# A change to a kernel

A Trainium2 kernel in raw Bass. Each change is traced through the code before it is run; then its result is given, and at the end why.

## The inputs

From the reference program:

~~~python
kernel_name = 'mk_gps_d1_gnn_r8_4f7cbd'
~~~

The reference program's inputs, by name, type and shape:

~~~text
x: float32 [6250, 256]
src: int32 [100000]
dst: int32 [100000]
edge_type_16: int32 [100000]
edge_weight1: float32 [100000, 1]
L0_gnn_weight: float32 [16, 256, 256]
L0_mix_Wqkv: float32 [256, 768]
L0_mix_Wproj: float32 [256, 256]
L0_mix_bproj: float32 [256]
L0_mix_ln_g: float32 [256]
L0_mix_ln_b: float32 [256]
L0_mix_Wg1: float32 [256, 64]
L0_mix_bg1: float32 [64]
L0_mix_Wg2: float32 [64, 256]
L0_mix_bg2: float32 [256]
L0_ffn_router_w: float32 [8, 256]
L0_ffn_w1: float32 [8, 256, 256]
L0_ffn_b1: float32 [8, 256]
L0_ffn_w2: float32 [8, 256, 256]
L0_ffn_b2: float32 [8, 256]
~~~

## The kernel

This version passes the check below. Parts that the changes do not touch are left out, as marked.

~~~python
from contextlib import ExitStack
import concourse.bass as bass
from concourse import mybir
ALU = mybir.AluOpType
ACT = mybir.ActivationFunctionType
AX = mybir.AxisListType
F32 = mybir.dt.float32
F32R = mybir.dt.float32r
I32 = mybir.dt.int32
U32 = mybir.dt.uint32
P = 128
EPS = 1e-5
HI, LO = 0, 1
PASSES = ((HI, HI), (LO, HI), (HI, LO))
class Tally:
    def __init__(self, sem):
        self.sem, self.n = sem, 0
    def inc(self, instruction):
        instruction.then_inc(self.sem, 1)
        self.n = self.n + 1
    def link(self, eng, instruction):
        self.inc(instruction)
        eng.wait_ge(self.sem, self.n)
def gps_layer(nc, x, src, dst, rel, norm, Wr, Wqkv, Wproj, bproj, ln_g, ln_b, Wg1, bg1, Wg2, bg2,
              router_w, w1, b1, w2, b2, out):
    N, C = x.shape
    E = src.shape[0]
    R = Wr.shape[0]
    X = router_w.shape[0]
    G = Wg1.shape[1]
    NT = -(-N // P)
    TAIL = N - (NT - 1) * P
    NP = NT // 2
    CC = C // P
    HEAD = C // 8
    NB = P // HEAD
    EPT = 16
    SUP = 4
    WIN = P
    STEP = 32
    SHIFT = 2
    ET = NT * EPT
    ER = 112
    EB = ET // ER
    PAD_DST = -100000
    VW = P + 1
    KVW = C + CC * VW
    WC = 4
    AHEAD = 2 * X
    FAR = 1 << 19
    SLOTS = 7
    RING = 16
    assert N * 16 == E and NT == 2 * NP + 1 and ET == EB * ER and NT % SLOTS == 0 and CC == 2
    table = nc.dram_tensor("table", [NT * P * R, C], F32).ap()
    kv_d = nc.dram_tensor("kv_d", [NT, P, KVW], F32).ap()
    xt_d = nc.dram_tensor("xt_d", [NT, P, 2 * C], F32).ap()
    hg_d = nc.dram_tensor("hg_d", [NT, G, P], F32).ap()
    dsl_d = nc.dram_tensor("dsl_d", [P, ET], F32).ap()
    gnn_d = nc.dram_tensor("gnn_d", [NT * P, C], F32).ap()
    ctx = ExitStack()
    with ctx:
        def sb(name, shape, dt, where=ctx):
            return where.enter_context(nc.sbuf_tensor(name, shape, dt))
        def sem(name):
            return ctx.enter_context(nc.semaphore(name))
        xres = sb("xres", [P, NT, C], F32)
        wreg = sb("wreg", [P, 2, 4, CC, WC, C], F32R)
        raw = sb("raw", [P, 2, CC * WC * C], F32)
        stg = sb("stg", [P, RING, C], F32)
        wproj = sb("wproj", [P, 2, CC, C], F32R)
        wqc = sb("wqc", [P, 2, CC, C], F32R)
        gidx = sb("gidx", [P, ET], I32)
        dpr = sb("dpr", [P, ET], F32)
        nrm = sb("nrm", [P, ET], F32)
        ident = sb("ident", [P, P], F32)
        ones = sb("ones", [P, P], F32)
# ... lines 77 to 109 left out
        mh = sb("mh", [P, 8, C], F32R, two)
        ml = sb("ml", [P, 8, C], F32R, two)
        sel = sb("sel", [P, 8, P], F32R, two)
# ... lines 113 to 116 left out
        idxcur = sb("idxcur", [P, 2 * EPT], I32, two)
        bank = [ctx.enter_context(nc.psum_tensor(f"bank{b}", [P, 512], F32)) for b in range(8)]
# ... lines 119 to 122 left out
        lo_i = raw[:, 1, 0:ET].bitcast(I32)
# ... lines 124 to 205 left out
        idx_cur = sem("idx_cur")
# ... lines 207 to 209 left out
        sel_done = sem("sel_done")
        edge_mm = sem("edge_mm")
        edge_add = sem("edge_add")
# ... lines 213 to 226 left out
        far_idx, far_dst, far_turn, far_row, far_uniq, far_in, far_msg, far_mm, far_sum, far_st, far_ld, far_x, \
            far_init = (sem("far_" + n) for n in ("idx", "dst", "turn", "row", "uniq", "in", "msg", "mm", "sum", "st",
                                                  "ld", "x", "init"))
        k_shift_diag = sem("k_shift_diag")
        kmb_mm = sem("kmb_mm")
        ctx_done = sem("ctx_done")
        wqc_done = sem("wqc_done")
        block = ctx.enter_context(nc.Block())
        def halves(t):
            return t.bitcast(F32)
        def edge_window(q):
            first = (STEP * q - WIN // 2) % P
            return dbl[:, (P - first) % P:(P - first) % P + P]
        def window_parts(q):
            return {0: [(64, 128, -1), (0, 64, 0)], 1: [(96, 128, -1), (0, 96, 0)],
                    2: [(0, 128, 0)], 3: [(32, 64, 0), (64, 128, 0), (0, 32, 1)]}[q]
        def apart(eng):
            eng.sem_inc(waited[eng_names.index(eng.engine)], 1)
        def first_phase_over(eng):
            eng.wait_ge(gnn_mm, 8 * NT)
            eng.wait_ge(bias_in, NT)
            eng.wait_ge(kmax_up, NT)
            eng.wait_ge(hgt_cp, NT)
            eng.wait_ge(kv_cp, 2 * NT)
            for b, n in ((0, NP + 1), (1, NP)):
                eng.wait_ge(xt_st[b], 16 * n)
                eng.wait_ge(kv_st[b], 16 * n)
                eng.wait_ge(hg_st[b], 16 * n)
        def adds_before(i, s):
            parts = sum(len(window_parts(q % 4)) for q in range(s))
            if isinstance(i, int) and i == 0 and s < 2:
                return s
            return 16 * i + parts - 2
        @block.sync
        def _(sp):
            sp.wait_ge(cleared, 1)
            for a, v in ((src_r, src), (rel_r, rel), (dst_r, dst), (norm_r, norm.rearrange("e a -> (e a)"))):
                a3 = a.rearrange("p (b e) -> p b e", b=EB)
                first = (ER - SHIFT) * P
                sp.dma_start(a3[SHIFT:ER, 0, :], v[0:first].rearrange("(p e) -> p e", e=P)).then_inc(edges_in, 16)
                mid = first + (EB - 2) * ER * P
                sp.dma_start(a3[:, 1:EB - 1, :], v[first:mid].rearrange("(b p e) -> p b e", p=ER, e=P)).then_inc(edges_in, 16)
                full = (E - mid) // P
                sp.dma_start(a3[0:full, EB - 1, :], v[mid:mid + full * P].rearrange("(p e) -> p e", e=P)).then_inc(edges_in, 16)
                sp.dma_start(a3[full:full + 1, EB - 1, 0:E - mid - full * P],
                             v[mid + full * P:E].rearrange("(a e) -> a e", a=1)).then_inc(edges_in, 16)
            sp.wait_ge(cleared, 2)
# ... lines 274 to 307 left out
            def load_slots(i):
                for s in range(SLOTS):
                    if not isinstance(i, int) or i > 0:
                        sp.wait_ge(ctx_mm, SLOTS * (i - 1) + s + 1)
                    sp.dma_start(slot[:, s, :], kv_d[bass.ds(SLOTS * i + s, 1)].rearrange("a p f -> (a p) f")
                                 ).then_inc(kv_in[s], 16)
# ... lines 314 to 317 left out
            def load_pair(p, nt):
                if not isinstance(p, int) or p > 0:
                    sp.wait_ge(proj_mm, p)
                sp.dma_start(halves(xtp[:, 0:nt, :]), xt_d[bass.ds(2 * p, nt)].rearrange("a p f -> p a f")).then_inc(xtp_in, 16)
                sp.dma_start(hgp[:, 0:nt, :], hg_d[bass.ds(2 * p, nt)].rearrange("a p f -> p a f")).then_inc(xtp_in, 16)
            def store_pair(p, nt):
                sp.wait_ge(y_add, 2 * X * p + X * nt + AHEAD)
                if nt == 2:
                    sp.dma_start(out[0:NP * 2 * P].rearrange("(a p) c -> p a c", p=P)[:, bass.ds(2 * p, 2), :],
                                 xres[:, bass.ds(2 * p, 2), :]).then_inc(out_st, 16)
                else:
                    sp.dma_start(out[(NT - 1) * P:N, :], xres[0:TAIL, NT - 1, :]).then_inc(out_st, 16)
            load_pair(0, 2)
            load_pair(1, 2)
# ... lines 332 to 340 left out
        def _(pool):
            pool.memset(ident[:], 0.0).then_inc(consts, 1)
            pool.memset(ones[:], 1.0).then_inc(consts, 1)
            pool.wait_ge(consts, 2)
            pool.affine_select(out=ident[:], in_=ident[:], compare_op=ALU.not_equal, fill=1.0, base=0,
                               pattern=[[-1, P]], channel_multiplier=1).then_inc(consts, 1)
            pool.iota(smallu[:, 0, :].bitcast(I32), pattern=[[1, X]], base=0, channel_multiplier=0).then_inc(consts, 1)
            pool.iota(raw[:, 0, 0:2 * P].bitcast(I32), pattern=[[0, 2], [1, P]], base=0,
                      channel_multiplier=0).then_inc(consts, 1)
            pool.iota(lo_i, pattern=[[STEP, ET // SUP], [0, SUP]], base=-WIN // 2,
                      channel_multiplier=0).then_inc(consts, 1)
            pool.wait_ge(consts, 6)
            pool.tensor_copy(iota8[:], smallu[:, 0, :].bitcast(I32)).then_inc(consts, 1)
            pool.tensor_copy(dbl[:], raw[:, 0, 0:2 * P].bitcast(I32)).then_inc(consts, 1)
            pool.dma_start(bpb[:], bproj.rearrange("(a c) -> a c", a=1).to_broadcast([P, C])).then_inc(bp_in, 16)
            pool.memset(half, -0.5).then_inc(consts, 1)
            pool.wait_ge(consts, 9)
            pool.wait_ge(cleared, 2)
            pool.wait_ge(bp_in, 16)
            pc = Tally(pool_chain)
            def load_x(i):
                pool.dma_start(xres[:, bass.ds(2 * i, 2), :],
                               x[0:NP * 2 * P].rearrange("(a p) c -> p a c", p=P)[:, bass.ds(2 * i, 2), :]
                               ).then_inc(x_in, 16)
            def load_tail():
                pool.dma_start(xres[0:TAIL, NT - 1, :], x[(NT - 1) * P:N, :]).then_inc(x_in, 16)
            def roots(k, i, b):
                pool.wait_ge(var_ready, k + 1)
                if not isinstance(i, int) or i > 0:
                    pool.wait_ge(hg_pre, k - 1)
                apart(pool)
                pc.link(pool, pool.tensor_scalar(ve[:, 0:1], mv[:, b, 1:2], EPS, None, ALU.add))
                pool.tensor_tensor(rstd[:, b:b + 1], ve[:, 0:1], half[:, 0:1], ALU.pow).then_inc(rstd_ready, 1)
                pool.wait_ge(rstd_ready, k + 1)
# ... lines 375 to 381 left out
                pool.tensor_tensor(xres[:, bass.ds(k, 1), :].rearrange("p a c -> p (a c)"),
                                   xres[:, bass.ds(k, 1), :].rearrange("p a c -> p (a c)"), bpb[:],
                                   ALU.add).then_inc(bias_in, 1)
            load_x(0)
            pool.wait_ge(x_in, 16)
# ... lines 387 to 411 left out
            with pool.If(far > 0):
# ... lines 413 to 416 left out
                pool.affine_select(out=f_low, in_=f_low, compare_op=ALU.is_gt, fill=0.0, base=0,
                                   pattern=[[-1, P]], channel_multiplier=1).then_inc(far_init, 1)
                pool.dma_start(f_dsl, dsl_d).then_inc(far_ld, 16)
                with pool.Fori(0, NT) as k:
# ... lines 421 to 423 left out
                with pool.Fori(0, ET) as t:
                    pool.tensor_copy(f_i[:, 0:1], gidx[:, bass.ds(t, 1)]).then_inc(far_idx, 1)
                    pool.wait_ge(far_idx, t + 1)
                    apart(pool)
                    pool.indirect_dma_start(stg[:, 0, :], None, table,
                                            bass.IndirectOffsetOnAxis(ap=f_i[:, 0:1], axis=0),
                                            bounds_check=NT * P * R - 1, oob_is_err=False).then_inc(far_in, 16)
                    pool.wait_ge(far_dst, t + 1)
                    apart(pool)
                    pool.indirect_dma_start(stg[:, 1, :], None, gnn_d,
                                            bass.IndirectOffsetOnAxis(ap=f_i[:, 1:2], axis=0),
                                            bounds_check=NT * P - 1, oob_is_err=False).then_inc(far_in, 16)
                    pool.wait_ge(far_sum, t + 1)
                    apart(pool)
                    pool.indirect_dma_start(gnn_d, bass.IndirectOffsetOnAxis(ap=f_i[:, 2:3], axis=0),
                                            stg[:, 2, :], None,
                                            bounds_check=NT * P - 1, oob_is_err=False).then_inc(far_st, 16)
                    pool.wait_ge(far_st, 16 * t + 16)
                with pool.Fori(0, NT) as k:
                    pool.dma_start(stg[:, 3:4, :], gnn_d.rearrange("(k p) c -> p k c", p=P)[:, bass.ds(k, 1), :]
                                   ).then_inc(far_ld, 16)
                    pool.wait_ge(far_x, k + 1)
            def gathers(i, groups):
                for s in range(groups):
                    if s % 4 == 0:
                        for g in range(4):
                            if not isinstance(i, int) or i > 0:
                                pool.wait_ge(gath[g], 64 * (2 * i - 1 + s // 4))
                        pool.tensor_copy(idxcur[:, s * SUP:(s + 4) * SUP],
                                         gidx[:, bass.ds((8 * i + s) * SUP, 4 * SUP)]).then_inc(idx_cur, 1)
                        pool.wait_ge(idx_cur, 2 * i + s // 4 + 1)
                    if s >= 4 or not isinstance(i, int) or i > 0:
                        pool.wait_ge(msg_lo, SUP * (8 * i + s - 3))
                        apart(pool)
                    for j in range(SUP):
                        pool.indirect_dma_start(
                            stg[:, (s % 4) * SUP + j, :], None, table,
                            bass.IndirectOffsetOnAxis(ap=idxcur[:, s * SUP + j:s * SUP + j + 1], axis=0),
                            bounds_check=NT * P * R - 1, oob_is_err=False).then_inc(gath[s % 4], 16)
                    if s == 0 and not (isinstance(i, int) and i < 2):
                        roots2(i - 2, 2)
            def roots2(p, nt):
                pool.wait_ge(var2_ready, 2 * p + nt)
                apart(pool)
                pc.link(pool, pool.tensor_scalar(ve[:, 0:nt], mv[:, 0:nt, 1], EPS, None, ALU.add))
                pool.tensor_tensor(rstd[:, 0:nt], ve[:, 0:nt], half[:, 0:nt], ALU.pow).then_inc(rstd2_ready, 1)
            gathers(0, 8)
            base = pc.n
            gathers(1, 8)
            with pool.Fori(2, NP) as i:
                pc.n = base + i - 2
                gathers(i, 8)
            pc.n = base + NP - 2
            gathers(NP, 4)
            roots2(NP - 1, 2)
            roots2(NP, 1)
        @block.scalar
        def _(act):
            chunks = [Wr[WC * n:WC * n + WC] for n in range(4)] + \
                     [w[WC * n:WC * n + WC] for w in (w1, w2) for n in range(2)]
            def load_chunk(n):
                for c in range(CC):
                    act.dma_start(raw[:, n % 2, :].rearrange("p (c r o) -> p c r o", c=CC, r=WC)[:, c],
                                  chunks[n].rearrange("r (c p) o -> p c r o", p=P)[:, c]).then_inc(raw_in[n % 2], 16)
            def split_hi(n):
                act.wait_ge(raw_in[n % 2], 32 * (n // 2 + 1))
                act.copy(wreg[:, HI, n % 4].rearrange("p c r o -> p (c r o)"), raw[:, n % 2, :]).then_inc(w_hi, 1)
# ... lines 491 to 495 left out
            act.wait_ge(setup_pe, 3)
            act.copy(nrm[:, 0:4 * ER], bank[4][:, 0:4 * ER]).then_inc(setup_act, 1)
            act.copy(nrm[:, 4 * ER:ET], bank[5][:, 0:ET - 4 * ER]).then_inc(setup_act, 1)
            act.wait_ge(mixw_in, 64)
            act.copy(wkvg[:, HI, :, 0:2 * C], wkv_raw[:]).then_inc(setup_act, 1)
# ... lines 501 to 509 left out
            def table_out(k, j):
                if j % 4 == 0:
                    if not isinstance(k, int) or k > 0:
                        act.wait_ge(tbl_st[j // 4], 16 * k)
                act.wait_ge(gnn_mm, 8 * k + j + 1)
                act.copy(stage[:, j // 4, (j % 4) * 512:(j % 4 + 1) * 512], bank[3 + j % 4][:]).then_inc(tbl_act, 1)
            def xt_high(k, i, b):
                act.wait_ge(xt_psum, k + 1)
                if not isinstance(i, int) or i > 0:
                    act.wait_ge(gnn_mm, 8 * k - 8)
                    act.wait_ge(xt_st[b], 16 * i)
                act.copy(xt[b][:, HI].rearrange("p c n -> p (c n)"), bank[0][:, 0:C]).then_inc(xt_hi, 1)
# ... lines 522 to 555 left out
            def exps(i):
                for s in range(SLOTS):
                    act.wait_ge(k_shift, SLOTS * i + s + 1)
                    act.activation(slot[:, s, 0:C], slot[:, s, 0:C], ACT.Exp).then_inc(k_exp, 1)
            with act.Fori(0, NT // SLOTS) as i:
# ... lines 561 to 564 left out
            def msgs(i, s, first):
                S = 8 * i + s
                act.wait_ge(gath[s % 4], 64 * (2 * i + s // 4 + 1))
                if s >= 2 or not first:
                    act.wait_ge(edge_mm, S - 1)
                for j in range(SUP):
                    act.activation(mh[:, (s % 2) * SUP + j, :], stg[:, (s % 4) * SUP + j, :], ACT.Copy,
                                   scale=nrm[:, bass.ds(SUP * S + j, 1)]).then_inc(msg_hi, 1)
            def cols2(t, n):
                return t.rearrange("p (c n) -> p c n", c=CC)[:, :, 0:n]
            def GATE(p, nt):
                act.wait_ge(gate_mm, p + 1)
                for c in range(CC):
                    act.activation(gate[:, c * 256:c * 256 + nt * P], bank[5][:, c * 256:c * 256 + nt * P], ACT.Tanh,
                                   bias=bg2h[:, c:c + 1], scale=0.5).then_inc(gate_act, 1)
                act.wait_ge(og_dve, p + 1)
                act.copy(og[:, HI, :, 0:nt * P], cols2(ogf, nt * P)).then_inc(og_hi, 1)
            def TURN(p, nt):
                act.wait_ge(tt_mm, p + 1)
                act.copy(tt[:, HI, :, 0:nt * P], cols2(bank[5][:], nt * P)).then_inc(tt_hi, 1)
            def LOGIT(p, nt):
                act.wait_ge(gap_dve, p + 1)
                act.activation(th[:, 0:nt], dlt[:, 0:nt], ACT.Tanh, scale=0.5).then_inc(gap_act, 1)
            def COMBT(p, nt):
                act.wait_ge(ct_mm, p + 1)
                act.copy(ct[:, 0:nt * P], bank[6][0:X, 0:nt * P]).then_inc(ct_act, 1)
            def LAYER1(p, nt, e):
                T = X * p + e
# ... lines 593 to 599 left out
                                   ACT.Gelu, bias=b1c[:, 2 * e + c:2 * e + c + 1]).then_inc(h_act, 1)
                act.wait_ge(h_act, 2 * T + 2)
                if e >= 2:
                    act.wait_ge(y_mm, T - 1)
                act.copy(ht[e % 2][:, HI, :, 0:nt * P], cols2(hf[e % 2], nt * P)).then_inc(h_hi, 1)
            def slot_of(i, s, groups, p1, n1, p2, n2):
                if s < groups:
                    msgs(i, s, isinstance(i, int) and i == 0)
                in_slot(s, p1, n1, p2, n2, GATE=GATE, TURN=TURN, LOGIT=LOGIT, COMBT=COMBT, LAYER1=LAYER1)
            run(act, slot_of, NP)
        @block.vector
        def _(dve):
            ch = Tally(dve_chain)
            dve.sem_inc(y_add, AHEAD)
            dve.memset(src_r, 0)
            dve.memset(rel_r, 0)
            dve.memset(dst_r, PAD_DST)
            dve.memset(norm_r, 0.0).then_inc(cleared, 1)
            dve.memset(vrow[:], 0.0)
            dve.memset(xres[96:P, NT - 1, :], 0.0)
            for b in range(2):
                for c in range(CC):
# ... lines 622 to 625 left out
            ch.inc(dve.scalar_tensor_tensor(out=erow[:, 0, :], in0=src_r, scalar=float(R), in1=rel_r,
                                            op0=ALU.mult, op1=ALU.add))
            ch.inc(dve.tensor_copy(erow[:, 1, :], dst_r))
            dve.wait_ge(setup_pe, 1)
            ch.inc(dve.tensor_copy(gidx[:, 0:4 * ER], bank[0][:, 0:4 * ER]))
            ch.inc(dve.tensor_copy(gidx[:, 4 * ER:ET], bank[1][:, 0:ET - 4 * ER]))
            dve.wait_ge(consts, 8)
            dve.wait_ge(setup_pe, 2)
            ch.inc(dve.tensor_tensor(dpr[:, 0:4 * ER], bank[2][:, 0:4 * ER], lo_i[:, 0:4 * ER], ALU.subtract))
            ch.link(dve, dve.tensor_tensor(dpr[:, 4 * ER:ET], bank[3][:, 0:ET - 4 * ER], lo_i[:, 4 * ER:ET], ALU.subtract))
            ch.link(dve, dve.tensor_scalar(mask, dpr[:], 0.0, None, ALU.is_lt))
            ch.link(dve, dve.scalar_tensor_tensor(out=mask, in0=dpr[:], scalar=PAD_DST / 2.0, in1=mask,
                                                  op0=ALU.is_gt, op1=ALU.mult))
# ... lines 639 to 667 left out
            def split_lo(n):
                dve.wait_ge(w_hi, n + 1)
                dve.tensor_tensor(wreg[:, LO, n % 4].rearrange("p c r o -> p (c r o)"), raw[:, n % 2, :],
                                  halves(wreg[:, HI, n % 4].rearrange("p c r o -> p (c r o)")),
                                  ALU.subtract).then_inc(w_lo, 1)
# ... lines 673 to 688 left out
            def table_out(k, j):
                if j % 4 == 1:
                    if not isinstance(k, int) or k > 0:
                        dve.wait_ge(tbl_st[j // 4], 16 * k)
                dve.wait_ge(gnn_mm, 8 * k + j + 1)
                dve.tensor_copy(stage[:, j // 4, (j % 4) * 512:(j % 4 + 1) * 512], bank[3 + j % 4][:]).then_inc(tbl_dve, 1)
            def xt_low(k, b):
                dve.wait_ge(xt_hi, k + 1)
                dve.tensor_tensor(xt[b][:, LO].rearrange("p c n -> p (c n)"), bank[0][:, 0:C],
                                  halves(xt[b][:, HI].rearrange("p c n -> p (c n)")), ALU.subtract).then_inc(xt_lo, 1)
            def tile_dve(k, i, b, rows, nxt):
# ... lines 700 to 703 left out
                dve.scalar_tensor_tensor(out=hgn[:, 0, :], in0=bank[2][:, 0:G], scalar=s2[:, b:b + 1], in1=g1b[:],
                                         op0=ALU.mult, op1=ALU.add).then_inc(hg_pre, 1)
                if nxt:
                    layer_norm(*nxt)
# ... lines 708 to 738 left out
            def shifts(i):
                for s in range(SLOTS):
                    dve.wait_ge(kv_in[s], 16 * i + 16)
                    dve.tensor_tensor(slot[:, s, 0:C], slot[:, s, 0:C], kmb[:], ALU.subtract).then_inc(k_shift, 1)
# ... lines 743 to 760 left out
            with dve.If(far > 0):
# ... lines 762 to 764 left out
                with dve.Fori(0, ET) as t:
# ... lines 766 to 768 left out
                    dve.tensor_copy(f_i[:, 1:2], dcol).then_inc(far_dst, 1)
                    dve.tensor_scalar(f_turn, ones[:], dcol, None, ALU.mult).then_inc(far_turn, 1)
                    dve.wait_ge(far_row, t + 1)
                    fch.link(dve, dve.tensor_scalar(f_same, bank[6][:, 0:P], dcol, None, ALU.is_equal))
                    fch.link(dve, dve.tensor_tensor(f_turn, f_same, f_low, ALU.mult))
                    fch.link(dve, dve.tensor_reduce(f_dup, f_turn, AX.X, ALU.add))
                    dve.scalar_tensor_tensor(out=f_i[:, 2:3], in0=f_dup, scalar=float(FAR), in1=dcol,
                                             op0=ALU.mult, op1=ALU.add).then_inc(far_uniq, 1)
                    dve.wait_ge(far_in, 32 * t + 32)
                    dve.tensor_scalar(stg[:, 3, :], stg[:, 0, :], nrm[:, bass.ds(t, 1)], None,
                                      ALU.mult).then_inc(far_msg, 1)
                    dve.wait_ge(far_mm, t + 1)
                    dve.wait_ge(far_uniq, t + 1)
                    dve.tensor_tensor(stg[:, 2, :], bank[7][:, 0:C], stg[:, 1, :], ALU.add).then_inc(far_sum, 1)
                with dve.Fori(0, NT) as k:
                    dve.wait_ge(far_ld, 16 * k + 16 * (NT + 2))
                    xk = xres[:, bass.ds(k, 1), :]
                    dve.tensor_tensor(xk, xk, stg[:, 3:4, :], ALU.add).then_inc(far_x, 1)
            with dve.Else():
                dve.sem_inc(dve_chain, 3 * ET)
            ch.n = ch.n + 3 * ET
            def msgs(i, s, first):
                S = 8 * i + s
                if s >= 2 or not first:
                    dve.wait_ge(edge_mm, S - 1)
                for j in range(SUP):
                    dve.tensor_scalar(sel[:, (s % 2) * SUP + j, :], edge_window(s % 4), dpr[:, bass.ds(SUP * S + j, 1)],
                                      None, ALU.is_equal).then_inc(sel_done, 1)
                for j in range(SUP):
                    m = (s % 2) * SUP + j
                    dve.wait_ge(msg_hi, SUP * S + j + 1)
                    dve.scalar_tensor_tensor(out=ml[:, m, :], in0=stg[:, (s % 4) * SUP + j, :],
                                             scalar=nrm[:, bass.ds(SUP * S + j, 1)], in1=halves(mh[:, m, :]),
                                             op0=ALU.mult, op1=ALU.subtract).then_inc(msg_lo, 1)
            def adds(i, s):
                dve.wait_ge(edge_mm, 8 * i + s + 1)
                if not (isinstance(i, int) and i == 0 and s == 0):
                    dve.wait_ge(edge_add, adds_before(i, s))
                for a, b, t in window_parts(s % 4):
                    if isinstance(i, int) and not 0 <= 2 * i + s // 4 + t < NT:
                        continue
                    k = 2 * i + s // 4 + t
                    xk = xres[a:b, bass.ds(k, 1), :].rearrange("p a c -> p (a c)")
                    dve.tensor_tensor(xk, bank[s % 2][a:b, 0:C], xk, ALU.add).then_inc(edge_add, 1)
            def cols2(t, n):
                return t.rearrange("p (c n) -> p c n", c=CC)[:, :, 0:n]
            def GATE(p, nt):
                n = nt * P
                dve.wait_ge(gate_act, 2 * p + 2)
                dve.wait_ge(out_mm, p + 1)
                dve.scalar_tensor_tensor(out=cols2(ogf, n), in0=cols2(gate, n), scalar=1.0,
                                         in1=cols2(bank[4][:], n), op0=ALU.add, op1=ALU.mult).then_inc(og_dve, 1)
            def GATE_LOW(p, nt):
                dve.wait_ge(og_hi, p + 1)
                dve.tensor_tensor(og[:, LO, :, 0:nt * P], cols2(ogf, nt * P),
                                  halves(og[:, HI, :, 0:nt * P]), ALU.subtract).then_inc(og_lo, 1)
            def STATS(p, nt):
                xp = xres[:, bass.ds(2 * p, nt), :]
                dve.wait_ge(proj_mm, p + 1)
                ch.link(dve, dve.tensor_tensor(xp, bank[4][:].rearrange("p (a c) -> p a c", a=2)[:, 0:nt], xp, ALU.add))
                apart(dve)
                for a in range(nt):
                    ch.inc(dve.bn_stats(stats[:, a, :], xres[:, bass.ds(2 * p + a, 1), :].rearrange("p a c -> p (a c)")))
                dve.wait_ge(dve_chain, ch.n)
                apart(dve)
                for a in range(nt):
                    dve.bn_aggr(mv[:, a, :], stats[:, a, :]).then_inc(var2_ready, 1)
            def NORM(p, nt):
                dve.wait_ge(rstd2_ready, p + 1)
                for a in range(nt):
                    dve.tensor_scalar(tn[:, a, :], xres[:, bass.ds(2 * p + a, 1), :].rearrange("p a c -> p (a c)"),
                                      mv[:, a, 0:1], rstd[:, a:a + 1], ALU.subtract, ALU.mult).then_inc(tn_dve, 1)
            def TURN_LOW(p, nt):
                dve.wait_ge(tt_hi, p + 1)
                dve.tensor_tensor(tt[:, LO, :, 0:nt * P], cols2(bank[5][:], nt * P),
                                  halves(tt[:, HI, :, 0:nt * P]), ALU.subtract).then_inc(tt_lo, 1)
            def LOGIT(p, nt):
                dve.wait_ge(logit_mm, p + 1)
                ch.link(dve, dve.tensor_copy(lg[:, 0:nt], bank[4][:, 0:nt * X].rearrange("p (a e) -> p a e", a=nt)))
                apart(dve)
                for a in range(nt):
                    ch.inc(dve.max(top[:, a, :], lg[:, a, :]))
                dve.wait_ge(dve_chain, ch.n)
                apart(dve)
                dve.tensor_tensor(dlt[:, 0:nt], top[:, 0:nt, 0], top[:, 0:nt, 1], ALU.subtract).then_inc(gap_dve, 1)
                for a in range(nt):
                    ch.inc(dve.max_index(smallu[:, a, :], top[:, a, :], lg[:, a, :]))
            def COMB(p, nt):
# ... lines 857 to 866 left out
                dve.wait_ge(y_add, 2 * X * p + AHEAD)
                dve.tensor_tensor(comb[:, 0:nt], cb2[:, 0:nt], lg[:, 0:nt], ALU.add).then_inc(comb_dve, 1)
                xp = xres[:, bass.ds(2 * p, nt), :]
                dve.tensor_tensor(xp, xp, tn[:, 0:nt], ALU.add).then_inc(acc_dve, 1)
            def BIAS2(p, nt):
                dve.wait_ge(b2_mm, p + 1)
                dve.wait_ge(acc_dve, p + 1)
                xp = xres[:, bass.ds(2 * p, nt), :]
                dve.tensor_tensor(xp, bank[7][:].rearrange("p (a c) -> p a c", a=2)[:, 0:nt], xp,
                                  ALU.add).then_inc(b2_add, 1)
            def LOW(p, nt, e):
                n = nt * P
                dve.wait_ge(h_hi, X * p + e + 1)
                dve.tensor_tensor(ht[e % 2][:, LO, :, 0:n], cols2(hf[e % 2], n),
                                  halves(ht[e % 2][:, HI, :, 0:n]), ALU.subtract).then_inc(h_lo, 1)
            def ADD(p, nt, e):
                dve.wait_ge(y_mm, X * p + e + 1)
                if e == 0:
                    dve.wait_ge(b2_add, p + 1)
                else:
                    dve.wait_ge(y_add, 2 * X * p + nt * e + AHEAD)
                for a in range(nt):
                    xk = xres[:, bass.ds(2 * p + a, 1), :].rearrange("p a c -> p (a c)")
                    dve.scalar_tensor_tensor(out=xk, in0=bank[6 + e % 2][:, a * C:(a + 1) * C],
                                             scalar=comb[:, a, e:e + 1], in1=xk, op0=ALU.mult,
                                             op1=ALU.add).then_inc(y_add, 1)
            def slot_of(i, s, groups, p1, n1, p2, n2):
                if not isinstance(i, int) and s == 0:
                    ch.n = ch.base + CHAIN2 * (i - 2)
                if s < groups:
                    msgs(i, s, isinstance(i, int) and i == 0)
                if s == 0 and not (isinstance(i, int) and i == 0):
                    if groups:
                        adds(i - 1, 7)
                elif 0 < s <= groups:
                    adds(i, s - 1)
                in_slot(s, p1, n1, p2, n2, GATE=GATE, GATE_LOW=GATE_LOW, STATS=STATS, NORM=NORM, TURN_LOW=TURN_LOW,
                        LOGIT=LOGIT, COMB=COMB, BIAS2=BIAS2, LOW=LOW, ADD=ADD)
            def before_loop():
                ch.base = ch.n
            def after_loop():
                ch.n = ch.base + CHAIN2 * (NP - 2)
            run(dve, slot_of, NP, before_loop, after_loop)
        @block.tensor
        def _(pe):
            pe.wait_ge(consts, 8)
            for a, (rows, at, need) in enumerate(((erow[:, 0, :], 0, 1), (erow[:, 1, :], 2, 2), (norm_r, 4, 2))):
                pe.wait_ge(dve_chain, need)
                for j in range(EB):
                    mm = pe.transpose(bank[at + j // 4][:, (j % 4) * ER:(j % 4 + 1) * ER],
                                      rows[:, j * P:(j + 1) * P], ident[0:ER, 0:ER])
                mm.then_inc(setup_pe, 1)
            pe.wait_ge(mixw_in, 64)
# ... lines 920 to 931 left out
            for c in range(CC):
                pe.matmul(bank[5][:, 0:G], lnbb[:, c, :], wg1_raw[:, c, :], start=(c == 0), stop=False)
            pe.matmul(bank[5][:, 0:G], ones[0:1, :], bg1r, start=False, stop=True)
            pe.matmul(bank[5][0:1, G:G + 1], cnt, ones[:, 0:1], start=True, stop=True).then_inc(setup_pe, 1)
            def three(dst, stat, mov, k0=0, chunks=CC):
                n = 0
                for c in range(chunks):
                    for a, b in PASSES:
                        mm = pe.matmul(dst, stat(a, c), mov(b, c), start=(n == 0), stop=(n == 3 * chunks - 1))
                        n += 1
                return mm
            def turn(k, b):
                pe.wait_ge(xn_ready, k + 1)
                if not isinstance(k, int) or k > 0:
                    pe.wait_ge(xt_lo, k)
                for c in range(CC):
                    mm = pe.transpose(bank[0][:, c * P:(c + 1) * P], xn[b][:, c * P:(c + 1) * P], ident[:])
                mm.then_inc(xt_psum, 1)
            def relations(k, b, j):
                if j % 2 == 0:
                    if j >= 4 or not isinstance(k, int) or k > 0:
                        pe.wait_ge(tbl_act, 4 * k + j // 2 - 1)
                else:
                    if j >= 4 or not isinstance(k, int) or k > 0:
                        pe.wait_ge(tbl_dve, 4 * k + (j - 3) // 2)
                w = 2 * (j % 2)
                three(bank[3 + j % 4][:], lambda a, c: xt[b][:, a, c, :],
                      lambda h, c: wreg[:, h, j // 2, c, w:w + 2, :].rearrange("p r o -> p (r o)")).then_inc(gnn_mm, 1)
# ... lines 960 to 984 left out
            with pe.Fori(1, NP) as i:
                tile_pe(2 * i, i, 0, (2 * i + 1, 1))
                tile_pe(2 * i + 1, i, 1, (2 * i + 2, 0))
            tile_pe(NT - 1, NP, 0, None)
            pe.wait_ge(kmax_up, NT)
            for c in range(CC):
# ... lines 991 to 993 left out
            pe.matmul(bank[1][:, 0:C], ones[:], dg[:], start=True, stop=True).then_inc(kmb_mm, 1)
            def contexts(i, first, last):
                for s in range(SLOTS):
                    pe.wait_ge(k_exp, SLOTS * i + s + 1)
                    rows = TAIL if last and s == SLOTS - 1 else P
                    for c in range(CC):
                        mm = pe.matmul(bank[2 + c][:, 0:VW], slot[0:rows, s, c * P:(c + 1) * P],
                                       slot[0:rows, s, C + c * VW:C + (c + 1) * VW],
                                       start=(first and s == 0), stop=(last and s == SLOTS - 1))
                    mm.then_inc(ctx_mm, 1)
            contexts(0, True, False)
            with pe.Fori(1, NT // SLOTS - 1) as i:
                contexts(i, False, False)
            contexts(NT // SLOTS - 1, False, True)
            pe.wait_ge(ctx_done, CC * NB)
            for d in range(CC):
                for c in range(CC):
                    mm = pe.matmul(bank[4][:, d * C + c * P:d * C + (c + 1) * P], wqt[:, c, d * P:(d + 1) * P],
                                   ctxbd[:, c, :], start=True, stop=True)
            mm.then_inc(setup_pe, 1)
            def edges(i, s, first):
                S = 8 * i + s
                if s >= 2 or not first:
                    pe.wait_ge(edge_add, adds_before(i, s - 1) if s >= 1 else adds_before(i - 1, 7))
                pe.wait_ge(sel_done, SUP * S + SUP)
                for j in range(SUP):
                    m = (s % 2) * SUP + j
                    pe.wait_ge(msg_lo, SUP * S + j + 1)
                    pe.matmul(bank[s % 2][:, 0:C], sel[:, m, :], mh[:, m, :], start=(j == 0), stop=False)
                    mm = pe.matmul(bank[s % 2][:, 0:C], sel[:, m, :], ml[:, m, :], start=False, stop=(j == SUP - 1))
                mm.then_inc(edge_mm, 1)
            def OUT(p, nt):
                n = nt * P
                pe.wait_ge(xtp_in, 32 * p + 32)
                if not isinstance(p, int) or p > 0:
                    pe.wait_ge(gap_dve, p)
                    pe.wait_ge(tt_lo, p)
                for v in range(CC):
                    mm = three(bank[4][:, v * 256:v * 256 + n], lambda a, c: wqc[:, a, c, v * P:(v + 1) * P],
                               lambda h, c: xtp[:, 0:nt, h * C + c * P:h * C + (c + 1) * P])
                mm.then_inc(out_mm, 1)
                for v in range(CC):
                    mm = pe.matmul(bank[5][:, v * 256:v * 256 + n], wg2[:, v * P:(v + 1) * P],
                                   hgp[:, 0:nt, :].rearrange("p a n -> p (a n)"), start=True, stop=True)
                mm.then_inc(gate_mm, 1)
            def PROJ(p, nt):
                pe.wait_ge(og_lo, p + 1)
                for a in range(nt):
                    mm = three(bank[4][:, a * C:(a + 1) * C], lambda h, c: og[:, h, c, a * P:(a + 1) * P],
                               lambda h, c: wproj[:, h, c, :])
                mm.then_inc(proj_mm, 1)
            def TURN(p, nt):
                pe.wait_ge(tn_dve, 2 * p + nt)
                for a in range(nt):
                    for c in range(CC):
                        mm = pe.transpose(bank[5][:, c * 256 + a * P:c * 256 + (a + 1) * P],
                                          tn[:, a, c * P:(c + 1) * P], ident[:])
                mm.then_inc(tt_mm, 1)
            def LOGIT(p, nt):
                pe.wait_ge(tt_lo, p + 1)
                for a in range(nt):
                    for m in range(2 * CC):
                        h, c = m // CC, m % CC
                        mm = pe.matmul(bank[4][:, a * X:(a + 1) * X], halves(tt[:, h, c, a * P:(a + 1) * P]),
                                       rwt[:, c, :], start=(m == 0), stop=(m == 2 * CC - 1))
                mm.then_inc(logit_mm, 1)
            def COMBT(p, nt):
                pe.wait_ge(comb_dve, p + 1)
                for a in range(nt):
                    mm = pe.transpose(bank[6][0:X, a * P:(a + 1) * P], comb[:, a, :], ident[:])
                mm.then_inc(ct_mm, 1)
            def BIAS2(p, nt):
                pe.wait_ge(ct_act, p + 1)
                for a in range(nt):
                    mm = pe.matmul(bank[7][:, a * C:(a + 1) * C], ct[:, a * P:(a + 1) * P], b2s[:],
                                   start=True, stop=True)
                mm.then_inc(b2_mm, 1)
            def LAYER1(p, nt, e):
                n = nt * P
                if e == 0:
                    pe.wait_ge(y_add, 2 * X * p + AHEAD)
                    pe.wait_ge(tt_lo, p + 1)
                else:
                    if e >= 2:
                        pe.wait_ge(h_act, 2 * (X * p + e) - 2)
# ... lines 1079 to 1083 left out
            def LAYER2(p, nt, e):
                pe.wait_ge(h_lo, X * p + e + 1)
                if e >= 2:
                    pe.wait_ge(y_add, 2 * X * p + nt * (e - 1) + AHEAD)
                elif e == 1:
                    pe.wait_ge(b2_add, p + 1)
                for a in range(nt):
                    mm = three(bank[6 + e % 2][:, a * C:(a + 1) * C], lambda h, c: ht[e % 2][:, h, c, a * P:(a + 1) * P],
                               lambda h, c: wreg[:, h, 2 + e // WC, c, e % WC, :])
                mm.then_inc(y_mm, 1)
            def slot_of(i, s, groups, p1, n1, p2, n2):
                in_slot(s, p1, n1, p2, n2, OUT=OUT, PROJ=PROJ, TURN=TURN, LOGIT=LOGIT, COMBT=COMBT, BIAS2=BIAS2,
                        LAYER1=LAYER1, LAYER2=LAYER2)
                if s < groups:
                    edges(i, s, isinstance(i, int) and i == 0)
            pe.wait_ge(dve_chain, FLAG_READY)
            far = pe.value_load(flag[0:1, 0:1], min_val=0, max_val=NT * P * R)
            with pe.If(far > 0):
                with pe.Fori(0, ET) as t:
                    pe.wait_ge(far_turn, t + 1)
                    pe.transpose(bank[6][:, 0:P], f_turn, ident[:]).then_inc(far_row, 1)
                    pe.wait_ge(far_msg, t + 1)
                    pe.matmul(bank[7][:, 0:C], f_same, stg[:, 3, :], start=True, stop=True).then_inc(far_mm, 1)
            pe.wait_ge(wqc_done, 1)
            run(pe, slot_of, NP)
EDGE_PREP = 13
WG1_READY = EDGE_PREP + 7
FLAG_READY = WG1_READY + 2
MIXW_READY = FLAG_READY + 3
CHAIN2 = 15
SLOTS_OF_PAIR = (
    ("-COMB", "-LAYER1 0", "-COMBT", "-LOW 0", "-LAYER1 1", "-BIAS2", "-LOW 1"),
    ("-LAYER2 0", "-LAYER1 2", "+OUT", "-ADD 0", "-LOW 2"),
    ("-LAYER2 1", "-LAYER1 3", "+GATE", "-LAYER2 2", "-ADD 1", "+GATE_LOW", "-LOW 3"),
# ... lines 1118 to 1120 left out
    ("+TURN", "-LAYER2 7", "+TURN_LOW", "-ADD 7"),
    ("+LOGIT",),
)
def in_slot(s, p1, n1, p2, n2, **steps):
    for entry in SLOTS_OF_PAIR[s]:
        name, *expert = entry[1:].split()
        p, nt = (p1, n1) if entry[0] == "+" else (p2, n2)
        if nt and name in steps:
            steps[name](p, nt, *map(int, expert))
def run(eng, slot_of, pairs, before_loop=None, after_loop=None):
    for s in range(8):
        slot_of(0, s, 8, None, 0, None, 0)
    for s in range(8):
        slot_of(1, s, 8, 0, 2, None, 0)
    if before_loop:
        before_loop()
    with eng.Fori(2, pairs) as i:
        for s in range(8):
            slot_of(i, s, 8, i - 1, 2, i - 2, 2)
    if after_loop:
        after_loop()
    for s in range(8):
        slot_of(pairs, s, 4, pairs - 1, 2, pairs - 2, 2)
    for s in range(8):
        slot_of(pairs + 1, s, 0, pairs, 1, pairs - 1, 2)
    for s in range(8):
        slot_of(pairs + 2, s, 0, None, 0, pairs, 1)
_INS = ['x', 'src', 'dst', 'edge_type_16', 'edge_weight1', 'L0_gnn_weight', 'L0_mix_Wqkv', 'L0_mix_Wproj',
        'L0_mix_bproj', 'L0_mix_ln_g', 'L0_mix_ln_b', 'L0_mix_Wg1', 'L0_mix_bg1', 'L0_mix_Wg2', 'L0_mix_bg2',
        'L0_ffn_router_w', 'L0_ffn_w1', 'L0_ffn_b1', 'L0_ffn_w2', 'L0_ffn_b2']
def kernel(**inputs):
    import numpy as _np
    import concourse.bacc as _bacc
    from concourse import mybir as _mybir
    from concourse.bass_utils import run_bass_kernel_spmd as _run
    nc = _bacc.Bacc("TRN2", target_bir_lowering=False, num_devices=1, dynamic_dma_scratch_size=8192)
    arrays, args = {}, []
    for name in _INS:
        a = _np.ascontiguousarray(inputs[name])
        arrays[f"in_{name}"] = a
        args.append(nc.dram_tensor(f"in_{name}", a.shape, _mybir.dt.from_np(a.dtype), kind="ExternalInput").ap())
    args.append(nc.dram_tensor("out_x", inputs["x"].shape, _mybir.dt.float32, kind="ExternalOutput").ap())
    gps_layer(nc, *args)
    r = _run(nc, [arrays], core_ids=[0])
    return r.results[0]["out_x"]
~~~

## The check

Each version is built for the chip and then run in the instruction-level simulator with its race detector on. The run must end, and the outputs must be finite and agree with the reference within bounds. A version can fail by a data race, a semaphore race, a deadlock, NaN or inf, wrong values, a read of memory that it has not written, or a refusal by the build. The simulator fills memory that was never written with NaN and refuses most reads of bytes that still belong to an earlier tile.

## Change 1, to the kernel above

~~~diff
--- before.py
+++ after.py
@@ -37,11 +37,12 @@
     EPT = 16
     SUP = 4
     WIN = P
-    STEP = 32
-    SHIFT = 2
-    ET = NT * EPT
-    ER = 112
-    EB = ET // ER
+    STEP = 64
+    SHIFT = 4
+    TAIL_GROUPS = EPT // SUP + 1
+    ER = 99
+    EB = 8
+    ET = ER * EB
     PAD_DST = -100000
     VW = P + 1
     KVW = C + CC * VW
@@ -50,7 +51,8 @@
     FAR = 1 << 19
     SLOTS = 7
     RING = 16
-    assert N * 16 == E and NT == 2 * NP + 1 and ET == EB * ER and NT % SLOTS == 0 and CC == 2
+    assert N * EPT == E and NT == 2 * NP + 1 and NT % SLOTS == 0 and CC == 2
+    assert -(-E // P) + SHIFT <= (8 * NP + TAIL_GROUPS) * SUP <= ET and 4 * EB * P == RING * C
     table = nc.dram_tensor("table", [NT * P * R, C], F32).ap()
     kv_d = nc.dram_tensor("kv_d", [NT, P, KVW], F32).ap()
     xt_d = nc.dram_tensor("xt_d", [NT, P, 2 * C], F32).ap()
@@ -238,8 +240,7 @@
             first = (STEP * q - WIN // 2) % P
             return dbl[:, (P - first) % P:(P - first) % P + P]
         def window_parts(q):
-            return {0: [(64, 128, -1), (0, 64, 0)], 1: [(96, 128, -1), (0, 96, 0)],
-                    2: [(0, 128, 0)], 3: [(32, 64, 0), (64, 128, 0), (0, 32, 1)]}[q]
+            return [(0, 128, 0)] if q else [(64, 128, -1), (0, 64, 0)]
         def apart(eng):
             eng.sem_inc(waited[eng_names.index(eng.engine)], 1)
         def first_phase_over(eng):
@@ -252,11 +253,8 @@
                 eng.wait_ge(xt_st[b], 16 * n)
                 eng.wait_ge(kv_st[b], 16 * n)
                 eng.wait_ge(hg_st[b], 16 * n)
-        def adds_before(i, s):
-            parts = sum(len(window_parts(q % 4)) for q in range(s))
-            if isinstance(i, int) and i == 0 and s < 2:
-                return s
-            return 16 * i + parts - 2
+        def adds_before(i, u):
+            return 6 * i + 3 * (u // 2) + 2 * (u % 2) - 1
         @block.sync
         def _(sp):
             sp.wait_ge(cleared, 1)
@@ -347,7 +345,7 @@
             pool.iota(smallu[:, 0, :].bitcast(I32), pattern=[[1, X]], base=0, channel_multiplier=0).then_inc(consts, 1)
             pool.iota(raw[:, 0, 0:2 * P].bitcast(I32), pattern=[[0, 2], [1, P]], base=0,
                       channel_multiplier=0).then_inc(consts, 1)
-            pool.iota(lo_i, pattern=[[STEP, ET // SUP], [0, SUP]], base=-WIN // 2,
+            pool.iota(lo_i, pattern=[[STEP, ET // (2 * SUP)], [0, 2 * SUP]], base=-WIN // 2,
                       channel_multiplier=0).then_inc(consts, 1)
             pool.wait_ge(consts, 6)
             pool.tensor_copy(iota8[:], smallu[:, 0, :].bitcast(I32)).then_inc(consts, 1)
@@ -449,8 +447,9 @@
                         for g in range(4):
                             if not isinstance(i, int) or i > 0:
                                 pool.wait_ge(gath[g], 64 * (2 * i - 1 + s // 4))
-                        pool.tensor_copy(idxcur[:, s * SUP:(s + 4) * SUP],
-                                         gidx[:, bass.ds((8 * i + s) * SUP, 4 * SUP)]).then_inc(idx_cur, 1)
+                        n = min(4, groups - s) * SUP
+                        pool.tensor_copy(idxcur[:, s * SUP:s * SUP + n],
+                                         gidx[:, bass.ds((8 * i + s) * SUP, n)]).then_inc(idx_cur, 1)
                         pool.wait_ge(idx_cur, 2 * i + s // 4 + 1)
                     if s >= 4 or not isinstance(i, int) or i > 0:
                         pool.wait_ge(msg_lo, SUP * (8 * i + s - 3))
@@ -474,7 +473,7 @@
                 pc.n = base + i - 2
                 gathers(i, 8)
             pc.n = base + NP - 2
-            gathers(NP, 4)
+            gathers(NP, TAIL_GROUPS)
             roots2(NP - 1, 2)
             roots2(NP, 1)
         @block.scalar
@@ -606,7 +605,7 @@
                 if s < groups:
                     msgs(i, s, isinstance(i, int) and i == 0)
                 in_slot(s, p1, n1, p2, n2, GATE=GATE, TURN=TURN, LOGIT=LOGIT, COMBT=COMBT, LAYER1=LAYER1)
-            run(act, slot_of, NP)
+            run(act, slot_of, NP, TAIL_GROUPS)
         @block.vector
         def _(dve):
             ch = Tally(dve_chain)
@@ -791,25 +790,25 @@
                 S = 8 * i + s
                 if s >= 2 or not first:
                     dve.wait_ge(edge_mm, S - 1)
-                for j in range(SUP):
-                    dve.tensor_scalar(sel[:, (s % 2) * SUP + j, :], edge_window(s % 4), dpr[:, bass.ds(SUP * S + j, 1)],
-                                      None, ALU.is_equal).then_inc(sel_done, 1)
+                dve.tensor_tensor(sel[:, (s % 2) * SUP:(s % 2 + 1) * SUP, :],
+                                  edge_window(s // 2 % 2).unsqueeze(1).to_broadcast([P, SUP, P]),
+                                  dpr[:, bass.ds(SUP * S, SUP)].unsqueeze(2).to_broadcast([P, SUP, P]),
+                                  ALU.is_equal).then_inc(sel_done, 1)
                 for j in range(SUP):
                     m = (s % 2) * SUP + j
                     dve.wait_ge(msg_hi, SUP * S + j + 1)
                     dve.scalar_tensor_tensor(out=ml[:, m, :], in0=stg[:, (s % 4) * SUP + j, :],
                                              scalar=nrm[:, bass.ds(SUP * S + j, 1)], in1=halves(mh[:, m, :]),
                                              op0=ALU.mult, op1=ALU.subtract).then_inc(msg_lo, 1)
-            def adds(i, s):
-                dve.wait_ge(edge_mm, 8 * i + s + 1)
-                if not (isinstance(i, int) and i == 0 and s == 0):
-                    dve.wait_ge(edge_add, adds_before(i, s))
-                for a, b, t in window_parts(s % 4):
-                    if isinstance(i, int) and not 0 <= 2 * i + s // 4 + t < NT:
+            def adds(i, u):
+                dve.wait_ge(edge_mm, 8 * i + min(2 * u + 2, TAIL_GROUPS if isinstance(i, int) and i == NP else 8))
+                if not (isinstance(i, int) and i == 0 and u == 0):
+                    dve.wait_ge(edge_add, adds_before(i, u))
+                for a, b, t in window_parts(u % 2):
+                    if isinstance(i, int) and not 0 <= 2 * i + u // 2 + t < NT:
                         continue
-                    k = 2 * i + s // 4 + t
-                    xk = xres[a:b, bass.ds(k, 1), :].rearrange("p a c -> p (a c)")
-                    dve.tensor_tensor(xk, bank[s % 2][a:b, 0:C], xk, ALU.add).then_inc(edge_add, 1)
+                    xk = xres[a:b, bass.ds(2 * i + u // 2 + t, 1), :].rearrange("p a c -> p (a c)")
+                    dve.tensor_tensor(xk, bank[u % 2][a:b, 0:C], xk, ALU.add).then_inc(edge_add, 1)
             def cols2(t, n):
                 return t.rearrange("p (c n) -> p c n", c=CC)[:, :, 0:n]
             def GATE(p, nt):
@@ -895,18 +894,17 @@
                     ch.n = ch.base + CHAIN2 * (i - 2)
                 if s < groups:
                     msgs(i, s, isinstance(i, int) and i == 0)
-                if s == 0 and not (isinstance(i, int) and i == 0):
-                    if groups:
-                        adds(i - 1, 7)
-                elif 0 < s <= groups:
-                    adds(i, s - 1)
+                if s == 0 and groups and not (isinstance(i, int) and i == 0):
+                    adds(i - 1, 3)
+                elif 0 < s <= groups and (s % 2 == 0 or s == groups):
+                    adds(i, (s - 1) // 2)
                 in_slot(s, p1, n1, p2, n2, GATE=GATE, GATE_LOW=GATE_LOW, STATS=STATS, NORM=NORM, TURN_LOW=TURN_LOW,
                         LOGIT=LOGIT, COMB=COMB, BIAS2=BIAS2, LOW=LOW, ADD=ADD)
             def before_loop():
                 ch.base = ch.n
             def after_loop():
                 ch.n = ch.base + CHAIN2 * (NP - 2)
-            run(dve, slot_of, NP, before_loop, after_loop)
+            run(dve, slot_of, NP, TAIL_GROUPS, before_loop, after_loop)
         @block.tensor
         def _(pe):
             pe.wait_ge(consts, 8)
@@ -1011,16 +1009,18 @@
                     mm = pe.matmul(bank[4][:, d * C + c * P:d * C + (c + 1) * P], wqt[:, c, d * P:(d + 1) * P],
                                    ctxbd[:, c, :], start=True, stop=True)
             mm.then_inc(setup_pe, 1)
-            def edges(i, s, first):
+            def edges(i, s, groups, first):
                 S = 8 * i + s
-                if s >= 2 or not first:
-                    pe.wait_ge(edge_add, adds_before(i, s - 1) if s >= 1 else adds_before(i - 1, 7))
-                pe.wait_ge(sel_done, SUP * S + SUP)
+                u = s // 2
+                if s % 2 == 0 and (u >= 2 or not first):
+                    pe.wait_ge(edge_add, adds_before(i, u - 1) if u else adds_before(i - 1, 3))
+                pe.wait_ge(sel_done, S + 1)
                 for j in range(SUP):
                     m = (s % 2) * SUP + j
                     pe.wait_ge(msg_lo, SUP * S + j + 1)
-                    pe.matmul(bank[s % 2][:, 0:C], sel[:, m, :], mh[:, m, :], start=(j == 0), stop=False)
-                    mm = pe.matmul(bank[s % 2][:, 0:C], sel[:, m, :], ml[:, m, :], start=False, stop=(j == SUP - 1))
+                    pe.matmul(bank[u % 2][:, 0:C], sel[:, m, :], mh[:, m, :], start=(s % 2 == 0 and j == 0), stop=False)
+                    mm = pe.matmul(bank[u % 2][:, 0:C], sel[:, m, :], ml[:, m, :], start=False,
+                                   stop=(j == SUP - 1 and (s % 2 == 1 or s == groups - 1)))
                 mm.then_inc(edge_mm, 1)
             def OUT(p, nt):
                 n = nt * P
@@ -1095,7 +1095,7 @@
                 in_slot(s, p1, n1, p2, n2, OUT=OUT, PROJ=PROJ, TURN=TURN, LOGIT=LOGIT, COMBT=COMBT, BIAS2=BIAS2,
                         LAYER1=LAYER1, LAYER2=LAYER2)
                 if s < groups:
-                    edges(i, s, isinstance(i, int) and i == 0)
+                    edges(i, s, groups, isinstance(i, int) and i == 0)
             pe.wait_ge(dve_chain, FLAG_READY)
             far = pe.value_load(flag[0:1, 0:1], min_val=0, max_val=NT * P * R)
             with pe.If(far > 0):
@@ -1105,7 +1105,7 @@
                     pe.wait_ge(far_msg, t + 1)
                     pe.matmul(bank[7][:, 0:C], f_same, stg[:, 3, :], start=True, stop=True).then_inc(far_mm, 1)
             pe.wait_ge(wqc_done, 1)
-            run(pe, slot_of, NP)
+            run(pe, slot_of, NP, TAIL_GROUPS)
 EDGE_PREP = 13
 WG1_READY = EDGE_PREP + 7
 FLAG_READY = WG1_READY + 2
@@ -1127,7 +1127,7 @@
         p, nt = (p1, n1) if entry[0] == "+" else (p2, n2)
         if nt and name in steps:
             steps[name](p, nt, *map(int, expert))
-def run(eng, slot_of, pairs, before_loop=None, after_loop=None):
+def run(eng, slot_of, pairs, tail_groups, before_loop=None, after_loop=None):
     for s in range(8):
         slot_of(0, s, 8, None, 0, None, 0)
     for s in range(8):
@@ -1140,7 +1140,7 @@
     if after_loop:
         after_loop()
     for s in range(8):
-        slot_of(pairs, s, 4, pairs - 1, 2, pairs - 2, 2)
+        slot_of(pairs, s, tail_groups, pairs - 1, 2, pairs - 2, 2)
     for s in range(8):
         slot_of(pairs + 1, s, 0, pairs, 1, pairs - 1, 2)
     for s in range(8):
~~~

### Trace

1. Hunks in order.
- Constants: STEP 64, SHIFT 4, TAIL_GROUPS 5, ER 99, EB 8, ET 792, and two asserts. These touch `gidx`, `dpr`, `nrm`, `dsl_d` and the staging views.
- `window_parts` and `adds_before` are rewritten for units of two groups. `lo_i` steps every 8 columns.
- `gathers`: the `idxcur` copy is clipped, and the tail has 5 groups.
- ACT `run` takes the tail count.
- DVE `msgs`: one broadcast `tensor_tensor` makes four `sel` planes, with `sel_done` +1.
- `adds` goes by unit, on `bank[u % 2]`. `slot_of` re-times the adds.
- PE `edges` accumulates two groups into one bank. `run` gains `tail_groups`.

2. Sizes. The old assert gave ET = 16·NT = EB·112, so NT = 7·EB, and NT is odd. CC = 2 gives C = 256, so `4 * EB * P == RING * C` is 4096 = 4096. With old EB = 7, NT = 49 and NP = 24. The second assert then reads ceil(E/128) + 4 <= (192+5)·4 = 788 <= 792. N is at most 6272, so E/128 is at most 784, and 788 holds. Other old EB values would not fit: EB = 5 gives NT = 35, which the asserts would also pass, while EB = 9 would need ET 1008 and overflow the two setup banks.

3. Edge loads. first = 95·128 and mid = (95 + 6·99)·128 = 689·128. For NT = 49, full is at most 784 − 689 = 95, so row `full:full + 1` stays below 99. Column t = b·99 + p holds edge group t − 4. The four leading columns and the trailing ones keep the memset values: src 0, dst −100000, norm 0.

4. Setup transposes. Each output is [128, 99] at offset (j%4)·99, and four of them end at column 396 < 512. `ET - 4 * ER` = 396, equal to columns 0:396 of the second bank. The operands are plain F32 from 99 partitions with `ident[0:ER, 0:ER]`, so the odd count has no half-word issue. `lo_i` has 99·8 = 792 values. The definitions of `erow`, `mask` and the staging views are left out and are not guessed at. `gidx`, `dpr` and `nrm` grow 32 bytes each.

5. Does the window select the right node? Unit u holds edge groups 8u−4 to 8u+3, about nodes 64u−32 to 64u+32, and lo = 64u−64. For even u, first = 64 and the slice is `dbl[:, 64:192]`, so plane column n matches dpr = (n+64)%128. Then dst mod 128 = n, with n >= 64 in the previous tile. That is `[(64, 128, -1), (0, 64, 0)]`. For odd u the slice is `dbl[:, 0:128]`, dst = 128k + n, and the part is the whole tile. The slack falls from 48 nodes to 32 each side, but out-of-window edges go to the `far > 0` branch, whose loops over the columns take their trip counts from ET on Pool, DVE and PE; the `dve_chain` compensation is also `3 * ET`. A narrower slack is therefore a matter of speed in the printed lines.

6. The new `tensor_tensor`. Output `sel[:, 4 planes, :]` is [128,4,128]. in0 repeats the 128 window values with a zero middle step, and in1 repeats each of four `dpr` columns with a zero inner step. Both inputs start at partition 0, so there is no split of quadrants. Integers this small compare exactly in fp32. `dbl` and `dpr` were written in setup. The producer still writes the F32R tile. Legal operands, as far as is printed.

7. `sel` handshake. DVE increments once per group after `wait_ge(edge_mm, S - 1)`, which says group S−2 is consumed, so planes of parity s%2 are free. PE waits `sel_done >= S + 1`. For S = 0 that is 1, for S = 9 it is 10, for the last S = 196 it is 197. The counts match.

8. `adds_before`. Actual increments are (0,0): 1, (0,1): 1, (0,2): 2, (0,3): 1, then 6 per i. The formula gives (0,1) 1, (0,2) 2, (0,3) 4, (1,0) 5, (1,1) 7, (2,0) 11. All agree; (0,0) would be −1 and is skipped. The tail, i = 24: u = 0 gives 2, u = 1 gives 1, u = 2 writes tile 48 and skips tile 49. No later printed wait needs the missing count.

9. Can PE overwrite a bank that DVE still reads? Unit u reuses the bank of unit u−2. For u = 2 PE waits `adds_before(i, 1)`, which covers unit 0. For u = 1 it waits `adds_before(i, 0)`, which covers (i−1,3). For u = 0 it waits `adds_before(i - 1, 3)`, which covers (i−1,2). The odd group of a unit adds no wait and only continues the same bank. In the other direction, adds wait `edge_mm` 8i+2u+2, the end of the unit, or 8·24+5 for the last. DVE and PE are kept off one bank together.

10. Accumulation. `start` is true only for s even and j = 0. The Trainium skill's PSUM page says such a matmul clears the written bits of its bank and quadrants; the second group runs without it and adds. The steps between two groups in printed lines use banks 4 to 7; LAYER1's bank is left out. The single-group tail unit starts at s = 4 and stops through `s == groups - 1`.

11. Timing of adds. With groups = 8 they run at s = 2, 4, 6 for u = 0, 1, 2, and u = 3 at the next s = 0. With groups = 5 they run at s = 2, 4 and then s = 5, (5−1)//2 = 2. i = 0, s = 0 does none; groups = 0 does none. Nothing is dropped, (23,3) included, at s = 0 of the tail.

12. Has STATS lost an ordering? Slot 3 formerly had an add whose `edge_add` wait covered the adds of slot 2; now slot 3 has none. STATS of p = i−1 reads tile 2i−1, last written by adds(i,0) in slot 2. It waits `proj_mm`, PROJ waits `og_lo`, and GATE_LOW increments that in slot 2 after waiting `og_hi`, which ACT raises only after GATE's `og_dve`. GATE follows adds(i,0) on DVE, and that queue is strict FIFO. The read is behind the write whichever omitted slot holds STATS. For p = 24, several waits on `dve_chain` lie between as well.

13. Deadlock? PE edges(i,2u+2) needs adds(u−1), issued by DVE in slot 2u after msgs, whose `edge_mm` need is only S−1. DVE adds(i,u) in slot 2u+2 need edges(i,2u+1), at the end of PE's slot 2u+1, and PE's in_slot work there depends on earlier DVE slots. Edges(i,2) needs adds(i−1,3), issued in DVE slot 0. No cycle is seen.

14. Tail gathers. At s = 4, n = 4, `idxcur[:, 16:20]` takes `gidx` columns 784:788, inside 792. `idx_cur` reaches 50 = 2·24+1+1. `msg_lo` must reach 4·193, which DVE's msgs(24,0) supplies. ACT waits `gath[0]` at 64·50, and slot 0 has had 50 uses. `roots2(23)` follows on Pool and is delayed only by that slot-0 message.

15. Weighing. Every count closes for the first, middle and last trips. The riskiest access is STATS reading `xres`, closed by `pe.wait_ge(og_lo, p + 1)` behind `proj_mm`; next is the broadcast `tensor_tensor`. The remaining doubt lies in the left-out views sized by EB and ER. The forecast is a pass.

Verdict before the run: it passes the check (chance of passing: 85 in 100).

### Result

The version passed the check.

## Why change 1 passed

A near version deadlocked:

~~~text
DeadlockException: Deadlock detected!
simulate(): machine quiescent with 44 timeline(s) still parked — deadlock:
  core 0 I-1194: parked on SemWait { wait: SyncWait { sync_type: semaphore, id: 130, ant_name: Some("var2_ready"), wait_mode: sem_ge_imm, wait_value: Some(49), wait_reg: None }, receive_overhead_ns: 8 }
  core 0 I-2064: parked on SemWait { wait: SyncWait { sync_type: semaphore, id: 184, ant_name: Some("ct_mm"), wait_mode: sem_ge_imm, wait_value: Some(24), wait_reg: None }, receive_overhead_ns: 8 }
[cut]
~~~

From that version to this one:

~~~diff
--- before.py
+++ after.py
@@ -897,5 +897,5 @@
                 if s == 0 and groups and not (isinstance(i, int) and i == 0):
                     adds(i - 1, 3)
-                elif s % 2 == 0 and 0 < s <= groups or s == groups:
+                elif 0 < s <= groups and (s % 2 == 0 or s == groups):
                     adds(i, (s - 1) // 2)
                 in_slot(s, p1, n1, p2, n2, GATE=GATE, GATE_LOW=GATE_LOW, STATS=STATS, NORM=NORM, TURN_LOW=TURN_LOW,
~~~

The easiest place to break is DVE's `slot_of` in the two drain rounds, where `groups` is 0. `elif 0 < s <= groups and (s % 2 == 0 or s == groups)` puts the bound over both alternatives, so with `groups` 0 no add is issued.

The near version's `s % 2 == 0 and 0 < s <= groups or s == groups` binds as `(...) or s == groups`. At i = 25, s = 0 the `if` fails because `groups` is 0, and `0 == 0` then calls `adds(25, -1)`. Its first line waits for `edge_mm` at 8·25 + min(0, 8) = 200. The PE increments it once per group, 8·24 + 5 = 197 times in all, so DVE stops.

The printed waits follow. `roots2(NP, 1)` needs `var2_ready` at 49, from STATS of p = 24, which DVE issues in round 25. `ct_mm` at 24 is likely ACT's COMBT of p = 23, which needs PE's transpose, and that needs `comb_dve` from COMB in slot 0 of the same round, behind the stuck add. The printed part does not show DVE's own wait, so that link is likely, from the code.

The rule is from the code: a wait value must not exceed the increments ever issued. The 197 issued cover the passing version's largest wait, 197 in the tail.

On a chip. No chip run of this version is shown, and a pass in the simulator leaves that open.

The trace in hindsight. The forecast was right. Step 11 decided it: it ran `groups` = 8, 5 and 0 through the new condition and found "groups = 0 does none", just the case the near version breaks. Steps 7 and 8 supplied the counts, 197 groups and the `edge_add` sums, and they recount correctly.

One sentence of step 2 is false: "Other old EB values would not fit" does not hold for EB = 5, since NT = 35 gives 560 + 4 = 564 <= (136 + 5)·4 = 564 <= 792, as the same sentence goes on to admit. Nothing in the forecast rests on it; the printed wait for `var2_ready` at 49 = 2·24 + 1 bears out NP = 24. 

Steps 4, 10 and 12 touch left-out lines: the views sized by ER and EB, LAYER1's bank and the slot of STATS. The run settles for the simulator that these do no harm on this input.

To carry over. When a change rewrites the condition that issues a step in a shared round function, evaluate it with Python's precedence for every group count passed, 0 in the drain rounds included, and compare the resulting wait with the total number of increments.
